# A change to a kernel

A Trainium2 kernel in raw Bass. Each change is traced through the code before it is run; then its result is given, and at the end why.

## The inputs

The reference program's inputs, by name, type and shape:

~~~text
x: float32 [4, 512, 256]
ctx_2048: float32 [4, 1601, 512]
mask_BxS2_if0: int32 [4, 1601]
L0_xattn_W_in: float32 [256, 256]
L0_xattn_b_in: float32 [256]
L0_xattn_g_res: float32 [256]
L0_xattn_g_init: float32 [512]
L0_ffn_gate_w: float32 [256, 8]
L0_ffn_w1: float32 [8, 256, 1024]
L0_ffn_w3: float32 [8, 256, 1024]
L0_ffn_w2: float32 [8, 1024, 256]
~~~

## The kernel

This version passes the check below. Parts that the changes do not touch are left out, as marked.

~~~python
import math
from contextlib import ExitStack
import numpy as np
import concourse.bass as bass
from concourse import mybir
P = 128
B, S, D = 4, 512, 256
S2, CD = 1601, 512
E, F = 8, 1024
T = B * S
TPB = S // P
PAIRS = TPB // 2
KD, KF = D // P, F // P
HALF = F // 2
EPS_LN, EPS_RMS, EPS_LOGP = 1e-5, 1e-5, 1e-3
# ... lines 16 to 26 stand in the diff
def build(nc, x, ctx, lens, w_in, b_in, g_res, g_init, gate_w, w1, w3, w2, out):
    f32, f32r, bf16 = mybir.dt.float32, mybir.dt.float32r, mybir.dt.bfloat16
    i32, u8, u32 = mybir.dt.int32, mybir.dt.uint8, mybir.dt.uint32
    ALU, ACT, AX = mybir.AluOpType, mybir.ActivationFunctionType, mybir.AxisListType
    ds = bass.ds
    logp = np.float32(-EPS_LOGP)
    dt = np.float32(-np.log(-np.expm1(logp)))
    a, c = float(np.exp(-dt)), float(np.exp(logp))
    decay = [c * a ** k for k in range(P) if c * a ** k >= float(np.finfo(np.float32).tiny)]
    stack = ExitStack()
    with stack:
        def sb(name, shape, dtype, on=stack):
            return on.enter_context(nc.sbuf_tensor(name, shape, dtype))
        def sem(name):
            return stack.enter_context(nc.semaphore(name))
        z_dram = nc.dram_tensor("z_rows", (T + P, D), f32, kind="Internal").ap()
        depool_dram = [nc.dram_tensor(f"depool_rows{b}", (S, D), f32, kind="Internal").ap() for b in range(B)]
# ... lines 44 to 49 left out
        ids_f = sb("ids_f", [P, T // P + 1], f32)
        neg_half = sb("neg_half", [P, 2 * TPB], f32)
        win = sb("win", [P, KD, D], f32)
        gres = sb("gres", [P, KD], f32)
        gate = sb("gate", [P, KD, E], f32)
        ginit = sb("ginit", [P, D], f32)
        bin_ = sb("bin", [P, D], f32)
        zeros = sb("zeros", [P, D], f32)
        UP = 2 * KD * F
        RAW = UP + KF * D
        raw = sb("raw", [P, 2, RAW], f32)
        raw_up = raw[:, :, 0:UP].rearrange("p s (m k f) -> p s m k f", m=2, k=KD)
        raw_dn = raw[:, :, UP:RAW].rearrange("p s (k d) -> p s k d", k=KF)
        raw_chunk = raw[:, :, :].rearrange("p s (m c) -> p (s m) c", m=3)
        with ExitStack() as early:
            batch = sb("batch", [P, 4, TPB, D], f32, early)
# ... lines 66 to 68 left out
            hi_idx, hi_w = (lists[:, a:a + N_LIST * v * TABLE].rearrange("p (n v c) -> p n v c", v=v, c=TABLE)
                            for a, v in ((0, 2), (N_LIST * 2 * TABLE, 3)))
        hT = sb("hT", [P, 2, 2, KF, P], f32r)
        hT_hi, hT_lo = hT[:, 0], hT[:, 1]
        gact = sb("gact", [P, F], f32)
        hmul = sb("hmul", [P, F], f32)
        dep, hp = (t[:, :].rearrange("p (j d) -> p j d", d=D) for t in (gact, hmul))
        with ExitStack() as early:
            sb("first_slot", [P, 2, RAW], f32, early)
            x_all = sb("x_all", [P, B * TPB, D], f32, early)
            ctx_sb = sb("ctx_sb", [P, 2, TPB, CD], f32, early)
            z = sb("z", [P, 2, TPB, D], f32, early)
            onehot_lo = sb("onehot_lo", [P, 2, CH, P], bf16, early)
# ... lines 82 to 84 left out
            hi_eq = early_rows[:, 0:N_LIST * TABLE].rearrange("p (n c) -> p n c", c=TABLE)
            startm = early_rows[:, N_LIST * TABLE:N_LIST * (TABLE + 2 * E)].bitcast(f32)\
# ... lines 87 to 90 left out
        dn_hi, dn_lo = (split[:, :, n, UP:RAW].rearrange("p s (k d) -> p s k d", k=KF) for n in range(2))
# ... lines 92 to 120 left out
        number = sb("number", [P, TABLE], f32)
        unused = sb("unused", [P, TABLE], f32)
# ... lines 123 to 125 left out
        idx_all = sb("idx_all", [P, TABLE], i32)
        w_all = sb("w_all", [P, TABLE], f32)
        NBC = B * CH
        with ExitStack() as early:
            ln_i = sb("ln_i", [P, B, CH], i32, early)
            ln_f = sb("ln_f", [P, 4, B, CH], f32, early)
            keep = sb("keep", [P, 4 * NBC], f32, early)
            ln_s = sb("ln_s", [P, 4, B, CH], f32, early)
            ln_c = sb("ln_c", [P, 4, NBC], i32, early)
            ln_t = sb("ln_t", [P, NBC], i32, early)
# ... lines 136 to 142 stand in the diff
        plugi = sb("plugi", [P, B * TPB], i32)
        n_i = sb("n_i", [P, E], i32)
        nblk = sb("nblk", [P, E], f32)
        cum = sb("cum", [P, E], f32)
        start = sb("start", [P, E], f32)
        stepm = sb("stepm", [P, 4, E], f32)
# ... lines 149 to 152 left out
        word = sb("word", [P, 1], f32)
        table = sb("table", [1, TABLE], i32)
        blocks_i = sb("blocks_i", [1, 1], i32)
# ... lines 156 to 158 left out
        xblk = sb("xblk", [P, 2, D], f32)
        xT_hi = sb("xT_hi", [P, 2, KD, P], f32r)
        xT_lo = sb("xT_lo", [P, 2, KD, P], f32r)
        yblk = sb("yblk", [P, 2, D], f32)
        iota_i = yblk[:, 0, 0:P].bitcast(i32)
        ids_i = yblk[:, 1, 0:T // P + 1].bitcast(i32)
        bank = [stack.enter_context(nc.psum_tensor(f"bank{n}", [P, HALF], f32)) for n in range(8)]
# ... lines 166 to 172 left out
        p_idx = bank[7][:, 256:256 + 2 * TABLE]
        p_w = bank[5][:, 0:3 * TABLE]
        p_word = bank[4][0:1, 0:TABLE]
        p_win = bank[2]
        p_gate, p_lin = [bank[0], bank[2]], [bank[1], bank[3]]
        p_hT = bank[4:6]
        p_xT = bank[6][:, 0:D]
        p_y = bank[7][:, 0:D]
        names = """lens_in small_in consts keep_ready bytes_ready iota_ready wT_ready scan_ready prefix_ready
            carry_step onehot_ready count_ready bmask_ready plugmm_ready plug_ready gw_ready pad_ready
            ids_ready base_step affine_step sq_ready st1_ready mv1_ready vin_ready rs_ready nb1_ready
            hn_ready tn_ready hnT_ready hp_ready depmm_ready dep_ready hmm_ready xd_ready x1_ready
            st2_ready mv2_ready vin2_ready rs2_ready nb2_ready z_ready tz_ready zT_ready logit_mm
            logit_ready top_ready topi_ready topf_ready gap_ready egap_ready den_ready
            wts_ready oh_ready picked_ready rank_mm posf_ready posm_ready rank_ready
            lohot_ready hi_step tile_step part_step list_mm idx_step fields_ready word_ready word_mm
# ... lines 189 to 195 stand in the diff
        ctx_in = [sem(f"ctx_in{b}") for b in range(B)]
        dep_rows = [sem(f"dep_rows{b}") for b in range(B)]
# ... lines 198 to 203 stand in the diff
        def raw_load(eng, e, slot, signal, parts=(0, 1, 2)):
            for m in parts:
                to = raw_dn[:, ds(slot, 1)] if m == 2 else raw_up[:, ds(slot, 1), m]
                eng.dma_start(to, (w1, w3, w2)[m][ds(e, 1)].rearrange("o (k p) n -> p (o k) n", p=P))\
                   .then_inc(signal, 16)
        def step_word(eng, i):
            entry, top = table[0:1, ds(i, 1)], (3 << CHUNK_BIT) - 1
            if eng is nc.tensor:
                return eng.value_load(entry).with_bounds(min_val=0, max_val=top)
            return eng.value_load(entry, min_val=0, max_val=top)
        def expert(word):
            return word & (E - 1)
        def chunk_of(word):
            return (word >> CHUNK_BIT).with_bounds(min_val=0, max_val=2)
        def expert_before(word):
            return (word >> PREV_BIT) & (E - 1)
# ... lines 220 to 233 stand in the diff
        def at_end(eng, blocks, drain):
            with eng.If(blocks & 1):
                drain(blocks - 1, 0)
            with eng.If((blocks + 1) & 1):
                drain(blocks - 1, 1)
        def split_hi(act, raw3, m):
            act.activation(split_chunk[:, ds(raw3 * 2 + m, 1)], raw_chunk[:, ds(raw3 + m, 1)], ACT.Copy)\
               .then_inc(s["hi_ready"], 1)
        def split_lo(dve, e, raw3, m, signal="lo_ready"):
            dve.wait_ge(s["hi_ready"], e * 3 + m + 1)
            dve.tensor_tensor(split_chunk[:, ds(raw3 * 2 + m + 3, 1)], raw_chunk[:, ds(raw3 + m, 1)],
                              split_chunk[:, ds(raw3 * 2 + m, 1)].bitcast(f32), ALU.subtract)\
               .then_inc(s[signal], 1)
        @block.sync
        def _(sp):
            sp.wait_ge(s["keep_ready"], 1)
            sp.dma_start(ln_i[0:FULL, :, :], lens[:, 0:FULL * CH].rearrange("b (p c) -> p b c", c=CH))\
              .then_inc(s["lens_in"], 16)
            sp.dma_start(ln_i[FULL:FULL + 1, :, 0:S2 - FULL * CH],
                         lens[:, FULL * CH:S2].unsqueeze(0)).then_inc(s["lens_in"], 16)
            def load_ctx(b):
                sp.dma_start(ctx_sb[:, b % 2], ctx[b, 0:S, :].rearrange("(j p) d -> p j d", p=P))\
                  .then_inc(ctx_in[b], 16)
            def load_x(b):
                sp.dma_start(x_all[:, b * TPB:(b + 1) * TPB, :], x[b].rearrange("(j p) d -> p j d", p=P))\
# ... lines 259 to 261 left out
            sp.dma_start(ginit[:, :], g_init[0:D].unsqueeze(0).broadcast_to([P, D])).then_inc(s["small_in"], 16)
            sp.dma_start(bin_[:, :], b_in.unsqueeze(0).broadcast_to([P, D])).then_inc(s["small_in"], 16)
            sp.dma_start(win[:, :, :], w_in.rearrange("(k p) n -> p k n", p=P)).then_inc(s["small_in"], 16)
            with nc.allow_non_contiguous_dma(reason="256 elements"):
                sp.dma_start(gres[:, :], g_res.rearrange("(k p) -> p k", p=P)).then_inc(s["small_in"], 16)
            sp.dma_start(gate[:, :, :], gate_w.rearrange("(k p) n -> p k n", p=P)).then_inc(s["small_in"], 16)
# ... lines 268 to 271 left out
            sp.wait_ge(s["pad_ready"], 1)
            sp.dma_start(z_dram[T:T + P, :], zeros[:, :]).then_inc(s["z_rows"], 16)
            parts = [(e, m) for e in range(2) for m in range(3)]
            for k in range(B + 2):
                if k >= 2:
                    b = k - 2
                    sp.wait_ge(s["x1_ready"], PAIRS * (b + 1))
                    sp.dma_start(out[b * S:(b + 1) * S, :].rearrange("(j p) d -> p j d", p=P),
                                 x_all[:, b * TPB:(b + 1) * TPB, :]).then_inc(s["x1_rows"], 16)
                if k + 2 < B:
                    sp.wait_ge(s["hp_ready"], TPB * (k + 1))
                    sp.wait_ge(s["sq_ready"], TPB * (k + 1))
                    load_ctx(k + 2)
                if k < B:
                    sp.wait_ge(s["dep_ready"], PAIRS * (k + 1))
                    sp.dma_start(depool_dram[k].rearrange("(j p) d -> p j d", p=P), dep)\
                      .then_inc(dep_rows[k], 16)
                if k >= 2:
                    sp.wait_ge(s["z_ready"], TPB * (b + 1))
                    sp.dma_start(z_dram[b * S:(b + 1) * S, :].rearrange("(j p) d -> p j d", p=P), z[:, b % 2])\
                      .then_inc(z_out[b], 16)
                for e, m in parts[max(k - 1, 0):k] if k < B + 1 else parts[k - 1:]:
                    raw_load(sp, e, e, s["raw_ready"] if e else s["raw_first"], (m,))
            sp.wait_ge(s["lo_first"], 3)
            sp.wait_ge(s["raw_ready"], RAW_SEM)
# ... lines 297 to 303 stand in the diff
                    settle(sp)
# ... lines 305 to 311 stand in the diff
            pool.memset(tri[:, :], 1.0).then_inc(s["affine_step"], 1)
            pool.memset(decayT[:, :], 0.0).then_inc(s["affine_step"], 1)
            pool.iota(iota_i, pattern=[[1, P]], base=0, channel_multiplier=0).then_inc(s["affine_step"], 1)
            pool.iota(ids_i, pattern=[[P, T // P + 1]], base=1, channel_multiplier=1)\
                .then_inc(s["affine_step"], 1)
            pool.memset(neg_half[:, :], -0.5).then_inc(s["affine_step"], 1)
# ... lines 318 to 321 left out
                               base=0, pattern=[[1, P]], channel_multiplier=-1).then_inc(s["consts"], 1)
            for k, v in enumerate(decay):
                if k:
                    pool.wait_ge(s["affine_step"], 6 + k)
                pool.affine_select(out=decayT[:, :], in_=decayT[:, :], compare_op=ALU.not_equal, fill=v,
                                   base=-k, pattern=[[1, 2 * P]], channel_multiplier=-1)\
# ... lines 328 to 336 stand in the diff
            def gather(b):
                pool.wait_ge(s["plug_ready"], 1)
                pool.wait_ge(dep_rows[b], 16)
                if b >= 2:
                    pool.wait_ge(s["xd_ready"], b - 1)
                for j in range(TPB):
                    n = b * TPB + j
                    pool.indirect_dma_start(dg[:, b % 2, j, :], None, depool_dram[b][:, :],
# ... lines 345 to 363 left out
            half = slice(0, B * TPB)
            pool.tensor_tensor(hi_idx[:, half, 1, :], hi_eq[:, half, :],
                               tiles_b[:, half].unsqueeze(2).broadcast_to([P, B * TPB, TABLE]), ALU.mult)\
                .then_inc(s["tile_step"], 1)
            split_lo(pool, 0, 0, 2, "lo_first")
            def block_rows(i, q):
                pool.wait_ge(s["gidx_ready"], i + 1)
                settle(pool)
                pool.indirect_dma_start(xblk[:, q, :], None, z_dram[:, :],
# ... lines 373 to 379 stand in the diff
                                        yblk[:, q, :], None, compute_op=ALU.add).then_inc(s["added_rows"], 16)
            pool.wait_ge(s["z_rows"], 16)
            for b in range(B):
                pool.wait_ge(z_out[b], 16)
            pool.wait_ge(s["sq_ready"], B * TPB)
            block_rows(0, 0)
            block_rows(1, 1)
            blocks = block_count(pool)
            pool.wait_ge(s["table_ready"], 1)
            pool.wait_ge(s["xT_done"], 1)
            block_rows(2, 0)
            pool.wait_ge(s["x1_rows"], 16 * B)
# ... lines 392 to 406 stand in the diff
                pool.wait_ge(blk_in[q], ((blocks + 4 - q) >> 1) * 16)
                settle(pool)
        @block.scalar
        def _(act):
            def squares(b):
                act.wait_ge(ctx_in[b], 16)
                for j in range(TPB):
                    n = b * TPB + j
                    if n >= 2:
                        act.wait_ge(s["sq_ready"], n - 1)
                    act.activation(xblk[:, n % 2, :].bitcast(bf16), ctx_sb[:, b % 2, j, :], ACT.Square,
# ... lines 418 to 426 left out
            def transposed_first(b):
                if b >= 2:
                    act.wait_ge(s["hmm_ready"], TPB * (b - 1))
                for n in range(PAIRS):
                    act.wait_ge(s["tn_ready"], b * TPB + 2 * n + 2)
                    act.activation(pair(hnT[b % 2], n), pT[n][:, :], ACT.Copy)\
# ... lines 433 to 441 left out
            def transposed_second(b):
                if b >= 1:
                    act.wait_ge(s["logit_mm"], b)
                for n in range(PAIRS):
                    act.wait_ge(s["tz_ready"], b * TPB + 2 * n + 2)
                    act.activation(pair(zT, n), pT[n][:, :], ACT.Copy)\
# ... lines 448 to 473 left out
            split_hi(act, 0, 2)
            act.wait_ge(s["table_ready"], 1)
            act.wait_ge(s["x1_rows"], 16 * B)
            for b in range(B):
                act.wait_ge(z_out[b], 16)
            def xT(i, q):
# ... lines 480 to 488 stand in the diff
                   .then_inc(s[f"silu{half}_done"], 1)
            def y(i, q):
                act.wait_ge(s["y_done"], i + 1)
                act.wait_ge(s["added_rows"], OUT_INIT + 16 * (i - 1))
# ... lines 493 to 505 stand in the diff
                    raw3 = ((e + 1) & 1) * 3
                    split_hi(act, raw3, chunk_of(word))
# ... lines 508 to 522 stand in the diff
            at_end(act, blocks, drain)
        @block.vector
        def _(dve):
            dve.memset(ln_i[:, :, :], 0).then_inc(s["keep_ready"], 1)
            dve.memset(keep[:, :], 1.0).then_inc(s["keep_ready"], 1)
            dve.wait_ge(s["keep_ready"], 2)
            dve.memset(keep[:, :].rearrange("p (n c) -> p n c", c=CH)[:, :, 0:1], 0.0).then_inc(s["keep_ready"], 1)
            dve.memset(zeros[:, :], 0.0).then_inc(s["pad_ready"], 1)
            dve.memset(base[:, :], 0.0).then_inc(s["base_step"], 1)
            dve.memset(ones[:, :], 1.0).then_inc(s["bf16_ready"], 1)
            dve.memset(ones_b[:, :], 1.0).then_inc(s["bf16_ready"], 1)
# ... lines 534 to 537 left out
            dve.tensor_scalar(iota_m8[:, :], iota_f[:, 0:TPB], -8.0, None, ALU.add).then_inc(s["iota_ready"], 1)
            for n, value in enumerate((1, 1 << PREV_BIT, F_CHUNK, F_W2, F_W3, F_LOAD, F_RUN, 1 << CHUNK_BIT)):
# ... lines 540 to 547 left out
            def lengths():
# ... lines 549 to 553 left out
                dve.tensor_tensor_scan(ln_s[:, :, :, :].rearrange("p k b c -> p (k b c)"), keep[:, :],
                                       ln_f[:, :, :, :].rearrange("p k b c -> p (k b c)"), 0.0, ALU.mult, ALU.add)\
                   .then_inc(s["scan_ready"], 1)
                dve.wait_ge(s["prefix_ready"], 1)
                dve.tensor_tensor(ln_c[:, :, :].rearrange("p k (b c) -> p (k b) c", c=CH),
                                  ln_s[:, :, :, :].rearrange("p k b c -> p (k b) c"),
                                  p_prefix.unsqueeze(2).broadcast_to([P, 4 * B, CH]), ALU.add)\
                   .then_inc(s["carry_step"], 1)
                n = 1
                for k in range(4):
# ... lines 564 to 567 left out
                    if k < 3:
# ... lines 569 to 571 left out
                        dve.tensor_tensor(ln_c[:, k + 1, :], ln_c[:, k + 1, :], ln_t[:, :], ALU.add)\
# ... lines 573 to 576 left out
                dve.scalar_tensor_tensor(low, ln_b[:, 1, :], 256.0, ln_b[:, 0, :], ALU.mult, ALU.add)\
                   .then_inc(s["carry_step"], 1)
                dve.scalar_tensor_tensor(high, ln_b[:, 3, :], 256.0, ln_b[:, 2, :], ALU.mult, ALU.add)\
# ... lines 580 to 583 left out
                dve.tensor_scalar(idx, low, float(S - 1), None, ALU.add).then_inc(s["carry_step"], 1)
# ... lines 585 to 592 left out
                dve.tensor_tensor(ok, ok0, ok1, ALU.add).then_inc(s["carry_step"], 1)
                dve.tensor_copy(low, lo_i).then_inc(s["carry_step"], 1)
                dve.wait_ge(s["carry_step"], n + 11)
                dve.scalar_tensor_tensor(hif, ok, -8.0, hi_i, ALU.mult, ALU.add).then_inc(s["carry_step"], 1)
# ... lines 597 to 611 left out
            def plugs_end():
                dve.wait_ge(s["plugmm_ready"], 1)
                dve.tensor_scalar(plugf[:, :, :].rearrange("p b j -> p (b j)"), p_plug, -1.0, 0.0, ALU.add, ALU.max)\
# ... lines 615 to 618 left out
            def stats_first(b):
# ... lines 620 to 628 left out
                dve.tensor_scalar(vin[:, 0:TPB], sumsq[:, b % 2, :], 1.0 / CD, EPS_RMS, ALU.mult, ALU.add)\
                   .then_inc(s["vin_ready"], 1)
                dve.wait_ge(s["mv1_ready"], TPB * (b + 1))
                dve.tensor_scalar(vin[:, TPB:2 * TPB], mv1[:, :, 1], 1.0 + EPS_RMS, EPS_LN * EPS_RMS,
                                  ALU.mult, ALU.add).then_inc(s["vin_ready"], 1)
            def norm_first(b):
# ... lines 635 to 644 left out
                for j in range(TPB):
                    dve.scalar_tensor_tensor(hp[:, j, :], ctx_sb[:, b % 2, j, 0:D], rs[:, b % 2, j:j + 1],
                                             ginit[:, :], ALU.mult, ALU.mult).then_inc(s["hp_ready"], 1)
            def depooled(b):
                if b >= 1:
                    dve.wait_ge(dep_rows[b - 1], 16)
                for n in range(PAIRS):
                    dve.wait_ge(s["depmm_ready"], b * TPB + 2 * n + 2)
                    dve.tensor_tensor(dep[:, 2 * n:2 * n + 2, :], pD[n][:, :].rearrange("p (j d) -> p j d", d=D),
                                      bin_[:, :].unsqueeze(1).broadcast_to([P, 2, D]), ALU.add)\
                       .then_inc(s["dep_ready"], 1)
            def second(b):
# ... lines 657 to 659 left out
                dve.tensor_tensor(flat, flat, dg[:, b % 2].rearrange("p j d -> p (j d)"), ALU.add)\
# ... lines 661 to 663 left out
                for n in range(PAIRS):
                    dve.wait_ge(s["hmm_ready"], b * TPB + 2 * n + 2)
                    dve.tensor_tensor(pair(xb, n), pair(xb, n), pH[n][:, :], ALU.add).then_inc(s["x1_ready"], 1)
# ... lines 667 to 675 left out
                dve.tensor_scalar(vin2[:, :], mv2[:, :, 1], EPS_LN, None, ALU.add).then_inc(s["vin2_ready"], 1)
# ... lines 677 to 680 left out
            def route(b):
# ... lines 682 to 689 left out
                dve.tensor_tensor(gap[:, :], top[:, :, 1], top[:, :, 0], ALU.subtract).then_inc(s["gap_ready"], 1)
# ... lines 691 to 695 left out
                tiles = slice(b * TPB, (b + 1) * TPB)
# ... lines 697 to 701 left out
                dve.tensor_tensor(picked[:, :, :], oh[:, 0, tiles], oh[:, 1, tiles], ALU.add)\
                   .then_inc(s["picked_ready"], 1)
            def places(b):
                tiles = slice(b * TPB, (b + 1) * TPB)
                dve.wait_ge(s["egap_ready"], b + 1)
                dve.tensor_scalar(den[:, :], egap[:, :], 1.0, None, ALU.add).then_inc(s["den_ready"], 1)
# ... lines 708 to 714 left out
                dve.tensor_tensor(posf[:, :, :], p_rank.rearrange("p (j e) -> p j e", e=E),
                                  base[:, :].unsqueeze(1).broadcast_to([P, TPB, E]), ALU.add)\
                   .then_inc(s["posf_ready"], 1)
                dve.wait_ge(s["posf_ready"], b + 1)
                dve.tensor_tensor(base[:, :], base[:, :], p_total, ALU.add).then_inc(s["base_step"], 1)
# ... lines 720 to 725 left out
                dve.tensor_reduce(blk[:, :, tiles], posm[:, :, :, :], AX.X, ALU.add).then_inc(s["rank_ready"], 1)
# ... lines 727 to 733 left out
            def place_rows(b):
                tiles = slice(b * TPB, (b + 1) * TPB)
# ... lines 736 to 741 left out
            def scale_win():
                dve.wait_ge(s["small_in"], 16 * 5)
                dve.wait_ge(s["wT_ready"], 1)
                for k in range(KD):
                    dve.tensor_scalar(win[:, k, :], p_win[:, k * D:(k + 1) * D], gres[:, k:k + 1], None, ALU.mult)\
# ... lines 747 to 788 left out
            count = [0]
            def tbl(ins):
                count[0] += 1
                ins.then_inc(s["tbl_step"], 1)
                dve.wait_ge(s["tbl_step"], count[0])
            dve.wait_ge(s["base_step"], 1 + B)
            dve.wait_ge(s["bf16_ready"], 14)
            tbl(dve.tensor_scalar(n_i[:, :], base[:, :], float(P - 1), None, ALU.add))
            tbl(dve.tensor_scalar(n_i[:, :], n_i[:, :], 7, None, ALU.logical_shift_right))
            tbl(dve.tensor_scalar(nblk[:, :], n_i[:, :], 1.0, None, ALU.max))
            tbl(dve.tensor_tensor_scan(cum[:, :], ones[:, 0:E], nblk[:, :], 0.0, ALU.mult, ALU.add))
            tbl(dve.tensor_tensor(start[:, :], cum[:, :], nblk[:, :], ALU.subtract))
# ... lines 801 to 804 left out
            tbl(dve.tensor_reduce(blk_v, startm, AX.X, ALU.add))
            tbl(dve.tensor_tensor(blk_v, blk_v, rank_hi[:, :, :].rearrange("p r j -> p (r j)"), ALU.add))
# ... lines 807 to 809 left out
            halves = [slice(r * B * TPB, (r + 1) * B * TPB) for r in range(2)]
            full3 = [P, B * TPB, TABLE]
            for r, half in enumerate(halves):
                dve.tensor_tensor(hi_eq[:, half, :], iota_f[:, 0:TABLE].unsqueeze(1).broadcast_to(full3),
# ... lines 814 to 816 left out
                dve.tensor_scalar(hi_idx[:, half, 0, :], hi_eq[:, half, :], ids_f[:, 0:1], None, ALU.mult)\
                   .then_inc(s["hi_step"], 1)
                if r == 1:
                    dve.tensor_tensor(hi_idx[:, half, 1, :], hi_eq[:, half, :],
                                      tiles_b[:, half].unsqueeze(2).broadcast_to(full3), ALU.mult)\
# ... lines 822 to 824 left out
            for n in range(3):
# ... lines 826 to 828 left out
                if n < 2:
                    dve.wait_ge(s["part_step"], 2 * n + 1)
                    dve.tensor_tensor(rests[n + 1], rests[n], w_parts[:, n, :], ALU.subtract)\
                       .then_inc(s["part_step"], 1)
            dve.wait_ge(s["list_mm"], 1)
            dve.tensor_copy(number[:, :], p_idx[:, 0:TABLE]).then_inc(s["idx_step"], 1)
            dve.wait_ge(s["idx_step"], 1)
            dve.scalar_tensor_tensor(number[:, :], p_idx[:, TABLE:2 * TABLE], float(P), number[:, :],
                                     ALU.mult, ALU.add).then_inc(s["idx_step"], 1)
            dve.wait_ge(s["idx_step"], 2)
            dve.scalar_tensor_tensor(unused[:, :], number[:, :], 0.0, ids_f[:, B * TPB:B * TPB + 1]
                                     .broadcast_to([P, TABLE]), ALU.is_equal, ALU.mult).then_inc(s["idx_step"], 1)
            dve.wait_ge(s["idx_step"], 3)
            dve.scalar_tensor_tensor(idx_all[:, :], number[:, :], -1.0, unused[:, :], ALU.add, ALU.add)\
               .then_inc(s["idx_ready"], 1)
            dve.wait_ge(s["idx_ready"], 1)
            dve.tensor_copy(gidx[:, :], idx_all[:, 0:2]).then_inc(s["gidx_ready"], 2)
            dve.tensor_copy(blocks_i[:, :], cum[0:1, E - 1:E]).then_inc(s["blocks_ready"], 1)
            at = ids_f[:, 0:1]
            done, last_, done_blocks, done_before = (stepm[:, n, :] for n in range(4))
            dve.tensor_scalar(done, cum[:, :], at, None, ALU.is_lt).then_inc(s["fields_ready"], 1)
# ... lines 850 to 856 stand in the diff
            dve.wait_ge(s["fields_ready"], 5)
            e_, last_, before_, e_before = (steps[:, n:n + 1] for n in range(4))
            j_, low6, low4, two_ = (low[:, n:n + 1] for n in range(4))
            f_e, f_before, f_chunk, f_w2, f_w3, f_load, f_run, f_m = (fields[:, n:n + 1] for n in range(8))
            dve.scalar_tensor_tensor(j_, at, 1.0, before_, ALU.subtract, ALU.subtract).then_inc(s["fields_ready"], 1)
            dve.tensor_scalar(f_e, e_, float(E - 1), None, ALU.min).then_inc(s["fields_ready"], 1)
# ... lines 863 to 865 left out
            dve.tensor_scalar(f_run, cum[:, E - 1:E], at, None, ALU.is_ge).then_inc(s["fields_ready"], 1)
# ... lines 867 to 872 left out
            dve.scalar_tensor_tensor(two_, j_, 2.0, f_w2, ALU.is_equal, ALU.add).then_inc(s["fields_ready"], 1)
# ... lines 874 to 878 left out
            dve.tensor_reduce(word[:, :], fields[:, :], AX.X, ALU.add).then_inc(s["word_ready"], 1)
# ... lines 880 to 887 left out
            def weights_out():
                dve.wait_ge(s["list_mm"], 2)
                dve.tensor_copy(w_all[:, :], p_w[:, 2 * TABLE:3 * TABLE]).then_inc(s["idx_ready"], 1)
                for n in (1, 0):
                    dve.wait_ge(s["idx_ready"], 3 - n)
                    dve.tensor_tensor(w_all[:, :], w_all[:, :], p_w[:, n * TABLE:(n + 1) * TABLE], ALU.add)\
                       .then_inc(s["idx_ready"], 1)
            def xT(i, q):
                dve.wait_ge(s["xThi_ready"], i + 1)
                dve.tensor_tensor(xT_lo[:, q].rearrange("p k t -> p (k t)"), p_xT,
                                  xT_hi[:, q].bitcast(f32).rearrange("p k t -> p (k t)"), ALU.subtract)\
                   .then_inc(s["xTlo_ready"], 1)
# ... lines 900 to 915 stand in the diff
            def meta(i, q):
                dve.wait_ge(s["idx_ready"], 4)
                dve.wait_ge(s["added_rows"], OUT_INIT + 16 * (i - 1))
# ... lines 919 to 935 stand in the diff
                    split_lo(dve, e + 1, raw3, chunk_of(word))
                    with dve.If(word & F_W2):
                        with dve.If(word & F_W3):
                            split_lo(dve, e + 1, raw3, 1)
                        split_lo(dve, e + 1, raw3, 2)
            dve.wait_ge(s["table_ready"], 1)
            dve.wait_ge(s["x1_rows"], 16 * B)
            for b in range(B):
                dve.wait_ge(z_out[b], 16)
            dve.wait_ge(s["lo_first"], 3)
            dve.sem_inc(s["lo_ready"], 3)
            xT(0, 0)
            next_index(2, 0, 1)
# ... lines 949 to 955 stand in the diff
            at_end(dve, blocks, drain)
        @block.tensor
        def _(pe):
            def prefix():
                pe.wait_ge(s["consts"], 2)
                pe.wait_ge(s["scan_ready"], 1)
                pe.matmul(p_prefix, tri[:, :], ln_s[:, :, :, CH - 1].rearrange("p k b -> p (k b)"),
                          start=True, stop=True).then_inc(s["prefix_ready"], 1)
            def boundaries(b):
                pe.wait_ge(s["onehot_ready"], b + 2)
# ... lines 966 to 981 left out
            def transposes(src, j, signal):
                for k in range(KD):
                    mm = pe.transpose(pT[j // 2][:, (j % 2) * D + k * P:(j % 2) * D + (k + 1) * P],
                                      src[:, j, k * P:(k + 1) * P], ident[:, :])
                mm.then_inc(signal, 1)
            def first(b):
# ... lines 988 to 991 left out
                for j in range(TPB):
                    pe.wait_ge(s["hp_ready"], b * TPB + j + 1)
                    acc = pD[j // 2][:, (j % 2) * D:(j % 2 + 1) * D]
# ... lines 995 to 1005 left out
            def through_win(b):
# ... lines 1007 to 1010 left out
                for j in range(TPB):
                    pe.wait_ge(s["hnT_ready"], b * PAIRS + j // 2 + 1)
                    for k in range(KD):
                        mm = pe.matmul(pH[j // 2][:, (j % 2) * D:(j % 2 + 1) * D],
# ... lines 1015 to 1052 left out
            for k in range(KD):
                for m in range(KD):
                    mm = pe.transpose(p_win[:, k * D + m * P:k * D + (m + 1) * P], win[:, m, k * P:(k + 1) * P],
# ... lines 1056 to 1083 left out
            pe.matmul(p_word, word[:, :], ident[:, 0:TABLE], start=True, stop=True).then_inc(s["word_mm"], 1)
# ... lines 1085 to 1089 left out
            def xT(i, q, half):
                pe.wait_ge(blk_in[q], 16 * (half + 1))
                for k in range(KD):
                    mm = pe.transpose(p_xT[:, k * P:(k + 1) * P], xblk[:, q, k * P:(k + 1) * P], ident[:, :])
                mm.then_inc(s["xT_done"], 1)
            def up(slot, q, part):
                def weights(t, k):
                    return [t[:, ds(slot, 1), m, k, part * HALF:(part + 1) * HALF].rearrange("p o f -> p (o f)")
                            for m in range(2)]
                for k in range(KD):
# ... lines 1100 to 1142 stand in the diff
            over_steps(pe, step)
            at_end(pe, blocks, drain)
_INS = ["x", "ctx_2048", "mask_BxS2_if0", "L0_xattn_W_in", "L0_xattn_b_in", "L0_xattn_g_res", "L0_xattn_g_init",
        "L0_ffn_gate_w", "L0_ffn_w1", "L0_ffn_w3", "L0_ffn_w2"]
def kernel(**inputs):
    import numpy as _np
    import concourse.bacc as _bacc
    from concourse import mybir as _mybir
    from concourse.bass_utils import run_bass_kernel_spmd as _run
    nc = _bacc.Bacc("TRN2", target_bir_lowering=False, num_devices=1)
    arrays, args = {}, []
# ... lines 1154 to 1157 left out
    args.append(nc.dram_tensor("out_0", (T + P, D), _mybir.dt.float32, kind="ExternalOutput").ap())
    build(nc, *args)
    r = _run(nc, [arrays], core_ids=[0])
    return r.results[0]["out_0"][0:T].reshape(B, S, D)
~~~

## The check

Each version is built for the chip and then run in the instruction-level simulator with its race detector on. The run must end, and the outputs must be finite and agree with the reference within bounds. A version can fail by a data race, a semaphore race, a deadlock, NaN or inf, wrong values, a read of memory that it has not written, or a refusal by the build. The simulator fills memory that was never written with NaN and refuses most reads of bytes that still belong to an earlier tile.

## Change 1, to the kernel above

~~~diff
--- before.py
+++ after.py
@@ -16,11 +16,14 @@
 BLOCKS = (2 * T + E * (P - 1) + E - 1) // P
 assert BLOCKS == 39
 STEP_PAIRS = BLOCKS // 2
-TABLE = 1 + 2 * STEP_PAIRS + 3
+TABLE = 2 + 2 * STEP_PAIRS + 3
+Q = 32
+NQ = P // Q
+EXCHANGE = 16 * NQ * NQ
 PREV_BIT = 3
 F_CHUNK, F_W2, F_W3, F_LOAD, F_RUN = (1 << n for n in range(6, 11))
 CHUNK_BIT = 11
-OUT_INIT = 32
+OUT_INIT = 48
 CH = -(-S2 // P)
 FULL = S2 // CH
 RAW_SEM = 48
@@ -136,7 +139,10 @@
             ln_b = sb("ln_b", [P, 4, NBC], i32, early)
             ln_v = sb("ln_v", [P, 8, NBC], f32, early)
             ln_p = sb("ln_p", [P, 3, NBC], i32, early)
-        dg = sb("dg", [P, 2, TPB, D], f32)
+        with ExitStack() as early:
+            dg = sb("dg", [P, 2, TPB, D], f32, early)
+        swap_in = sb("swap_in", [P, 2, NQ, KF, Q], f32)
+        swap_out = sb("swap_out", [P, 2, NQ, KF, Q], f32)
         onehot_hi = sb("onehot_hi", [P, NBC, TPB], bf16)
         bmask = sb("bmask", [P, B, TPB], bf16)
         plugf = sb("plugf", [P, B, TPB], f32)
@@ -189,7 +195,7 @@
             blocks_ready bf16_ready idx_ready z_rows tbl_step table_ready
             raw_first raw_ready hi_ready lo_first lo_ready x1_rows added_rows
             up0_done up1_done silu0_done silu1_done h0_done h1_done th0_done th1_done
-            hT0hi_ready hT0lo_ready hT1hi_ready hT1lo_ready xT_done xThi_ready xTlo_ready
+            swap_ready hThi_ready hTlo_ready drainhi_ready drainlo_ready xT_done xThi_ready xTlo_ready
             gidx_ready meta_ready y_done y_ready settled_pool settled_sp""".split()
         s = {n: sem(n) for n in names}
         x_in = [sem(f"x_in{b}") for b in range(B)]
@@ -198,6 +204,7 @@
         dg_in = [sem(f"dg_in{b}") for b in range(B)]
         z_out = [sem(f"z_out{b}") for b in range(B)]
         blk_in = [sem(f"blk_in{q}") for q in range(2)]
+        swapped = [sem(f"swapped{q}") for q in range(2)]
         block = stack.enter_context(nc.Block())
         def pair(t, n):
             return t[:, 2 * n:2 * n + 2, :].rearrange("p j d -> p (j d)")
@@ -220,14 +227,17 @@
         def settle(eng):
             eng.sem_inc(s[f"settled_{'pool' if eng is nc.gpsimd else 'sp'}"], 1)
         def over_steps(eng, body):
-            body(0, 0, 0, step_word(eng, 0))
+            for i in range(2):
+                body(i, i, 0, step_word(eng, i))
             with eng.Fori(0, STEP_PAIRS) as pair:
-                word = step_word(eng, pair * 2 + 1)
+                word = step_word(eng, pair * 2 + 2)
                 with eng.If(word & F_RUN):
-                    body(pair * 2 + 1, 1, pair, word)
-                    word = step_word(eng, pair * 2 + 2)
+                    body(pair * 2 + 2, 0, pair + 1, word)
+                    word = step_word(eng, pair * 2 + 3)
                     with eng.If(word & F_RUN):
-                        body(pair * 2 + 2, 0, pair + 1, word)
+                        body(pair * 2 + 3, 1, pair + 1, word)
+        def after(i, n):
+            return not isinstance(i, int) or i >= n
         def block_count(eng):
             eng.wait_ge(s["blocks_ready"], 1)
             return eng.value_load(blocks_i[:, :], min_val=E, max_val=BLOCKS)
@@ -297,7 +307,17 @@
             sp.wait_ge(s["xT_done"], 1)
             raw_load(sp, 2, 0, s["raw_ready"])
             sp.wait_ge(s["table_ready"], 1)
+            def exchange(i, q):
+                sp.wait_ge(s["swap_ready"], 2 * (i + 1))
+                if after(i, 2):
+                    sp.wait_ge(s["hTlo_ready"], i - 1)
+                    settle(sp)
+                for a in range(NQ):
+                    for b in range(NQ):
+                        sp.dma_start(swap_out[b * Q:(b + 1) * Q, q, a], swap_in[a * Q:(a + 1) * Q, q, b])\
+                          .then_inc(swapped[q], 16)
             def step(i, q, half, word):
+                exchange(i, q)
                 with sp.If(word & F_LOAD):
                     e = expert(word).with_bounds(min_val=0, max_val=E - 4)
                     sp.wait_ge(s["lo_ready"], e * 3 + 6)
@@ -305,7 +325,11 @@
                     sp.wait_ge(s["raw_ready"], RAW_SEM * (e + 2))
                     settle(sp)
                     raw_load(sp, e + 3, (e + 1) & 1, s["raw_ready"])
+            blocks = block_count(sp)
             over_steps(sp, step)
+            for q in range(2):
+                sp.wait_ge(swapped[q], ((blocks + 1 - q) >> 1) * EXCHANGE)
+                settle(sp)
         @block.gpsimd
         def _(pool):
             pool.memset(ident[:, :], 0.0).then_inc(s["affine_step"], 1)
@@ -328,9 +352,8 @@
                     .then_inc(s["affine_step"], 1)
             def pad_out():
                 pool.wait_ge(s["pad_ready"], 1)
-                for n in range(2):
-                    pool.dma_start(out[T + n * P // 2:T + (n + 1) * P // 2, :], zeros[0:P // 2, :])\
-                        .then_inc(s["added_rows"], OUT_INIT // 2)
+                for a, n in ((0, P // 2), (P // 2, P // 4), (P * 3 // 4, P // 4)):
+                    pool.dma_start(out[T + a:T + a + n, :], zeros[0:n, :]).then_inc(s["added_rows"], 16)
             def pow1(b):
                 pool.wait_ge(s["vin_ready"], 2 * (b + 1))
                 pool.tensor_tensor(rs[:, b % 2], vin[:, :], neg_half[:, :], ALU.pow).then_inc(s["rs_ready"], 1)
@@ -373,7 +396,7 @@
                                         bass.IndirectOffsetOnAxis(ap=gidx[:, q:q + 1], axis=0))\
                     .then_inc(blk_in[q], 16)
             def add_rows(i, q):
-                pool.wait_ge(s["y_ready"], i + 2)
+                pool.wait_ge(s["y_ready"], i + 3)
                 pool.wait_ge(s["added_rows"], OUT_INIT + 16 * i)
                 settle(pool)
                 pool.indirect_dma_start(out[:, :], bass.IndirectOffsetOnAxis(ap=itok[:, q:q + 1], axis=0),
@@ -392,15 +415,19 @@
             def step(i, q):
                 pool.wait_ge(s["xT_done"], i + 2)
                 block_rows(i + 3, 1 - q)
-                if not isinstance(i, int):
-                    add_rows(i - 1, 1 - q)
+                if after(i, 2):
+                    add_rows(i - 2, q)
+            def drain(i, q):
+                add_rows(i - 1, 1 - q)
+                add_rows(i, q)
             step(0, 0)
+            step(1, 1)
             with pool.Fori(0, STEP_PAIRS) as pair:
-                with pool.If(step_word(pool, pair * 2 + 1) & F_RUN):
-                    step(pair * 2 + 1, 1)
-                    with pool.If(step_word(pool, pair * 2 + 2) & F_RUN):
-                        step(pair * 2 + 2, 0)
-            at_end(pool, blocks, add_rows)
+                with pool.If(step_word(pool, pair * 2 + 2) & F_RUN):
+                    step(pair * 2 + 2, 0)
+                    with pool.If(step_word(pool, pair * 2 + 3) & F_RUN):
+                        step(pair * 2 + 3, 1)
+            at_end(pool, blocks, drain)
             pool.wait_ge(s["added_rows"], OUT_INIT + blocks * 16)
             settle(pool)
             for q in range(2):
@@ -480,9 +507,14 @@
                 act.wait_ge(s["xT_done"], i + 1)
                 act.activation(xT_hi[:, q], p_xT, ACT.Copy).then_inc(s["xThi_ready"], 1)
             def hT(i, q, half):
-                act.wait_ge(s[f"th{half}_done"], i + 1)
-                act.activation(hT_hi[:, q, half * KF // 2:(half + 1) * KF // 2], p_hT[half][:, :], ACT.Copy)\
-                   .then_inc(s[f"hT{half}hi_ready"], 1)
+                act.wait_ge(swapped[q], EXCHANGE * half)
+                act.activation(hT_hi[:, q].rearrange("p k (a t) -> p a k t", a=NQ), swap_out[:, q], ACT.Copy)\
+                   .then_inc(s["hThi_ready"], 1)
+            def hT_last(i, q, part):
+                act.wait_ge(s[f"th{part}_done"], 1)
+                ks = slice(part * KF // 2, (part + 1) * KF // 2)
+                act.activation(hT_hi[:, q, ks], p_hT[part][:, :], ACT.Copy)\
+                   .then_inc(s["drainhi_ready"], 1)
             def silu(i, half):
                 act.wait_ge(s[f"up{half}_done"], i + 1)
                 act.activation(gact[:, half * HALF:(half + 1) * HALF], p_gate[half][:, :], ACT.Silu)\
@@ -493,13 +525,13 @@
                 act.wait_ge(s["meta_ready"], i + 1)
                 act.activation(yblk[:, q, :], p_y, ACT.Copy, scale=wtok[:, q:q + 1]).then_inc(s["y_ready"], 1)
             def step(i, q, half, word):
-                later = not isinstance(i, int) or i > 0
                 silu(i, 0)
-                if later:
-                    hT(i - 1, 1 - q, 1)
                 xT(i + 1, 1 - q)
                 silu(i, 1)
-                hT(i, q, 0)
+                if after(i, 1):
+                    hT(i - 1, 1 - q, half + q)
+                if after(i, 2):
+                    y(i - 2, q)
                 with act.If(word & F_CHUNK):
                     e = expert(word)
                     act.wait_ge(s["raw_ready"], RAW_SEM * (e + 1))
@@ -508,15 +540,16 @@
                     with act.If(word & F_W2):
                         with act.If(word & F_W3):
                             split_hi(act, raw3, 1)
-                        if later:
-                            act.wait_ge(s["y_done"], i)
+                            if after(i, 1):
+                                act.wait_ge(s["y_done"], i)
                         split_hi(act, raw3, 2)
-                if later:
-                    y(i - 1, 1 - q)
             def drain(i, q):
-                hT(i, q, 1)
+                hT_last(i, q, 0)
+                hT_last(i, q, 1)
+                hT(i - 1, 1 - q, (i + 1) >> 1)
+                y(i - 1, 1 - q)
                 y(i, q)
-            act.sem_inc(s["y_ready"], 1)
+            act.sem_inc(s["y_ready"], 2)
             blocks = block_count(act)
             xT(0, 0)
             over_steps(act, step)
@@ -850,7 +883,7 @@
             dve.tensor_scalar(last_, cum[:, :], at, None, ALU.is_equal).then_inc(s["fields_ready"], 1)
             dve.scalar_tensor_tensor(done_blocks, cum[:, :], at, nblk[:, :], ALU.is_lt, ALU.mult)\
                .then_inc(s["fields_ready"], 1)
-            dve.tensor_scalar(done_before, cum[:, :], -1.0, at, ALU.subtract, ALU.is_lt)\
+            dve.tensor_scalar(done_before, cum[:, :], -2.0, at, ALU.subtract, ALU.is_lt)\
                .then_inc(s["fields_ready"], 1)
             dve.wait_ge(s["fields_ready"], 4)
             dve.tensor_reduce(steps[:, :], stepm[:, :, :], AX.X, ALU.add).then_inc(s["fields_ready"], 1)
@@ -900,16 +933,27 @@
             def h(i, part):
                 cols = slice(part * HALF, (part + 1) * HALF)
                 dve.wait_ge(s[f"silu{part}_done"], i + 1)
-                if not isinstance(i, int) or i > 0:
-                    dve.wait_ge(s[f"th{part}_done"], i)
                 dve.tensor_tensor(hmul[:, cols], gact[:, cols], p_lin[part][:, :], ALU.mult)\
                    .then_inc(s[f"h{part}_done"], 1)
-            def hT(i, q, part):
+            def turn(i, q, half, part):
+                dve.wait_ge(s[f"h{part}_done"], i + 1)
+                if after(i, 2):
+                    dve.wait_ge(swapped[q], EXCHANGE * half)
                 ks = slice(part * KF // 2, (part + 1) * KF // 2)
-                dve.wait_ge(s[f"hT{part}hi_ready"], i + 1)
+                dve.transpose(swap_in[:, q, :, ks, :].rearrange("p b k t -> p k b t"),
+                              hmul[:, part * HALF:(part + 1) * HALF].rearrange("p (k b t) -> p k b t", b=NQ, t=Q))\
+                   .then_inc(s["swap_ready"], 1)
+            def hT(i, q, signal="hTlo_ready"):
+                dve.wait_ge(s["hThi_ready"], i + 1)
+                dve.tensor_tensor(hT_lo[:, q].rearrange("p k (a t) -> p a k t", a=NQ), swap_out[:, q],
+                                  hT_hi[:, q].bitcast(f32).rearrange("p k (a t) -> p a k t", a=NQ), ALU.subtract)\
+                   .then_inc(s[signal], 1)
+            def hT_last(i, q, part):
+                dve.wait_ge(s["drainhi_ready"], part + 1)
+                ks = slice(part * KF // 2, (part + 1) * KF // 2)
                 dve.tensor_tensor(hT_lo[:, q, ks].rearrange("p k t -> p (k t)"), p_hT[part][:, :],
                                   hT_hi[:, q, ks].bitcast(f32).rearrange("p k t -> p (k t)"), ALU.subtract)\
-                   .then_inc(s[f"hT{part}lo_ready"], 1)
+                   .then_inc(s["drainlo_ready"], 1)
             def next_index(i, q, half):
                 dve.wait_ge(blk_in[q], 16 * half)
                 dve.tensor_copy(gidx[:, q:q + 1], idx_all[:, ds(i, 1)]).then_inc(s["gidx_ready"], 1)
@@ -919,17 +963,18 @@
                 dve.tensor_copy(wtok[:, q:q + 1], w_all[:, ds(i, 1)])
                 dve.tensor_copy(itok[:, q:q + 1], idx_all[:, ds(i, 1)]).then_inc(s["meta_ready"], 1)
             def step(i, q, half, word):
-                later = not isinstance(i, int) or i > 0
                 h(i, 0)
-                if later:
-                    hT(i - 1, 1 - q, 1)
-                    meta(i - 1, 1 - q)
                 xT(i + 1, 1 - q)
+                turn(i, q, half, 0)
                 next_index(i + 3, 1 - q, half + q + 1)
-                if not later:
+                if not after(i, 1):
                     weights_out()
                 h(i, 1)
-                hT(i, q, 0)
+                turn(i, q, half, 1)
+                if after(i, 1):
+                    hT(i - 1, 1 - q)
+                if after(i, 2):
+                    meta(i - 2, q)
                 with dve.If(word & F_CHUNK):
                     e = expert(word)
                     raw3 = ((e + 1) & 1) * 3
@@ -949,7 +994,10 @@
             weight_rows(0)
             weight_rows(1)
             def drain(i, q):
-                hT(i, q, 1)
+                hT_last(i, q, 0)
+                hT_last(i, q, 1)
+                hT(i - 1, 1 - q, "drainlo_ready")
+                meta(i - 1, 1 - q)
                 meta(i, q)
             blocks = block_count(dve)
             over_steps(dve, step)
@@ -1100,43 +1148,41 @@
                     mm = three((p_gate[part][:, :], p_lin[part][:, :]), xT_hi[:, q, k, :], xT_lo[:, q, k, :],
                                weights(up_hi, k), weights(up_lo, k), k == 0, k == KD - 1)
                 mm.then_inc(s[f"up{part}_done"], 1)
-            def hT(i, part):
+            def hT_last(i, part):
                 pe.wait_ge(s[f"h{part}_done"], i + 1)
                 for k in range(KF // 2):
                     f0 = (part * KF // 2 + k) * P
                     mm = pe.transpose(p_hT[part][:, k * P:(k + 1) * P], hmul[:, f0:f0 + P], ident[:, :])
                 mm.then_inc(s[f"th{part}_done"], 1)
-            def down(i, q, e, slot, by_halves=False):
-                if by_halves:
-                    pe.wait_ge(s["hT0lo_ready"], i + 1)
-                    pe.wait_ge(s["y_ready"], i + 1)
-                else:
-                    pe.wait_ge(s["hT1lo_ready"], i + 1)
+            def down(i, q, e, slot, ready, count):
+                pe.wait_ge(ready, count)
+                pe.wait_ge(s["y_ready"], i + 2)
                 pe.wait_ge(s["lo_ready"], e * 3 + 3)
                 for k in range(KF):
-                    if by_halves and k == KF // 2:
-                        pe.wait_ge(s["hT1lo_ready"], i + 1)
                     w_hi, w_lo = ([t[:, ds(slot, 1), k, :].rearrange("p o d -> p (o d)")] for t in (dn_hi, dn_lo))
                     mm = three((p_y,), hT_hi[:, q, k, :], hT_lo[:, q, k, :], w_hi, w_lo, k == 0, k == KF - 1)
                 mm.then_inc(s["y_done"], 1)
             def step(i, q, half, word):
-                later = not isinstance(i, int) or i > 0
                 slot = word & 1
                 pe.wait_ge(s["xTlo_ready"], i + 1)
                 pe.wait_ge(s["lo_ready"], expert(word) * 3 + 2)
+                if after(i, 1):
+                    pe.wait_ge(s["h0_done"], i)
                 up(slot, q, 0)
-                if not later:
+                if not after(i, 1):
                     lists(p_w, hi_w, (8, 11))
-                if later:
-                    hT(i - 1, 1)
                 xT(i + 1, 1 - q, half + q)
+                if after(i, 1):
+                    pe.wait_ge(s["h1_done"], i)
                 up(slot, q, 1)
-                hT(i, 0)
-                if later:
-                    down(i - 1, 1 - q, expert_before(word), (word >> PREV_BIT) & 1)
+                if after(i, 2):
+                    down(i - 2, q, expert_before(word), (word >> PREV_BIT) & 1, s["hTlo_ready"], i - 1)
             def drain(i, q):
-                hT(i, 1)
-                down(i, q, E - 1, (E - 1) & 1, by_halves=True)
+                hT_last(i, 0)
+                hT_last(i, 1)
+                word = step_word(pe, i + 1)
+                down(i - 1, 1 - q, expert_before(word), (word >> PREV_BIT) & 1, s["drainlo_ready"], 3)
+                down(i, q, E - 1, (E - 1) & 1, s["drainlo_ready"], 3)
             pe.wait_ge(s["table_ready"], 1)
             blocks = block_count(pe)
             xT(0, 0, 0)
~~~

### Trace

1. The hunks, in order.
 - Constants: `TABLE` 42 to 43, new `Q`=32, `NQ`=4, `EXCHANGE`=256; `OUT_INIT` 32 to 48.
 - SBUF: `dg` becomes early; `swap_in` and `swap_out` are added.
 - Semaphores: four hT names go, five arrive, plus `swapped[2]`.
 - `over_steps`: two static steps, then pairs from i=2; `after` is new.
 - SP: `exchange` with 16 DMAs per step, and a final wait.
 - Pool: three pad DMAs; adds lag two steps.
 - ACT: `hT` reads `swap_out`; `hT_last` only at drain; `y(i-2)`; `y_ready` preset to 2.
 - DVE: `done_before` shift of 2; `turn`, `hT`, `hT_last`, `meta(i-2)`.
 - PE: waits on `h*_done`, `down(i-2)`, new drain with `step_word(pe, i + 1)`.

2. Table size and indices. `STEP_PAIRS`=19, so steps are 0, 1 and 2..39; at most 39 blocks run, so the last i is 38. `next_index(i+3)` reads column 41 < 43. The drain reads word `blocks` ≤ 39. `p_idx` takes 86 of its 256 fp32 columns; `p_w` takes 129. All closes.

3. Does `expert_before` name the expert of i-2? `at` is p+1. `done_before` is cum+2 < i+1, so cum ≤ i-2, which counts experts finished at block i-2. For the drain word at index `blocks`, it gives block blocks-2 = i-1, the one `down(i - 1, ...)` needs. Correct.

4. Space and overlay. `dg` is 2·4·256·4 = 8192 bytes; `swap_in` is 2·4·8·32·4 = 8192 and takes its place; `swap_out` adds 8192. The printed large buffers come to about 197 KiB after the change: raw 48, split region 96, hT 16, gact and hmul 8, swap 16, xblk/xT/yblk 8, win/ginit/bin/zeros 5. The small ones are partly left out, so no total can be closed; the usable figure is 208 KiB, and nothing shown passes it. The old `ln_*` group is 6864 bytes (NBC=52), all under `swap_in`. `dg`'s last reader is DVE in `second`; DVE later waits `x1_rows` 16·B, which follows `x1_ready` of every batch. The first `turn` comes after that.

5. Data layout. `turn` transposes 32x32 blocks: swap_in[a·32+t, b, k, j] = hmul[a·32+j, k·128+b·32+t]. The DMA copies partitions a·32.. block b to partitions b·32.. block a. So swap_out[b·32+t, a, k, j] holds token a·32+j, feature k·128+b·32+t. The ACT view `p k (a t) -> p a k t` places it at hT[b·32+t, k, a·32+j], the form `down` wants. The 32x32 DVE transpose is SBUF to SBUF by the Trainium skill's VectorE page. Operands have three free dims, and the two-source layout is named in the Trainium skill's page on DVE scalar operands as three 3-D patterns, so they fit if the partition is counted apart, as the SBUF page's operand form has it. That a 4-byte dtype is accepted, the Trainium skill does not say.

6. `swapped` counts. ACT at i=1 (q=1, half=0) waits swapped[0] ≥ 256: exchange 0. At i=2 (0,1): swapped[1] ≥ 256: exchange 1. At i=3 (1,1): swapped[0] ≥ 512: exchange 2. Drain i=8: swapped[1] ≥ 9>>1=4 rounds (1,3,5,7). Drain i=9: swapped[0] ≥ 5 rounds (0..8). All are full counts. Can the next round's increments meet them? Exchange i waits `hTlo_ready` i-1, so `hT(i-2)` has consumed the previous round. No mixing. SP's final wait for 8 blocks is 4 and 4 rounds, correct.

7. Reuse of the swap buffers. `turn(2, q=0, half=1)` waits swapped[0] ≥ 256, so the DMA reads of round 0 are over. `swap_out[q]` is overwritten only after the DVE subtraction, which follows ACT's copy by `hThi_ready`. Closed.

8. hmul reuse on DVE: `h(i,0)` overwrites what `turn(i-1,0)` read. Is there an order beyond queue order? `turn(i-1,1)` waits `h1_done` i, the completion of an instruction later than `turn(i-1,0)` in a strict FIFO. For `h(i,1)`, `turn(i,0)` waits `h0_done` i+1, later than `turn(i-1,1)`. The read-after-write h to turn has its own wait. It rests on FIFO completion within DVE, which leaves small doubt.

9. PSUM of the up projection. The old guard ran through the `h*_done` waits in PE's per-step `hT`. Now PE waits `h0_done` i before `up(...,0)` and `h1_done` i before `up(...,1)`, covering p_lin, and gact by way of `up*_done` and silu. After `lists`, banks 4 and 5 are touched by PE only at drain, long after `weights_out`.

10. hT slot reuse. ACT's `hT(i-1)` at step i overwrites what down(i-3) read; ACT's `y(i-3)` at step i-1 waited y_done i-2. Drain: `hT_last(i,q)` follows `y(i-2)`. The `hi_w` lists lie beneath hT; ACT's first hT needs swap_ready 2, hence `up1_done`, which PE issues after `lists`, and matmuls complete in order. Closed.

11. Preset counts. y_ready after y(j) is j+3; `add_rows(i)` waits i+3; `down(i)` waits i+2, meaning y(i-1) has read p_y. Drain: down(i-1) waits i+1, met by y(i-2). `meta(0)` and `y(0)` wait 32 with three pad DMAs of 16; formerly 16 with two. Could that be a wrong release? For the data of yblk, itok and wtok, which have no earlier add, nothing depends on which two landed; `add_rows(0)` waits all 48. Later y(j) waits for adds 0..j-2, which frees slot q.

12. Weight overwrites, single-block expert (F_W3) at step i. Chunk 2 for e+1 replaces e-1's down weights, and down(i-1) now runs in PE step i+1. ACT waits y_done i there. Is that a cycle? PE step i+1 needs lo_ready (e+1)·3+2: chunks 0 and 1, split before the wait. It needs xTlo i+2, h0 and h1 of step i, all earlier in DVE's step; gather i+2, issued in Pool step i-1; hTlo i and y_ready i+1, both before the F_CHUNK block. So down(i-1) runs and ACT goes on. With two blocks (F_W2 alone, j=1), the last down of e-1 is i-2, which y(i-2) already waited for. With three, it is older. At i=0 and for expert 1's slot no earlier expert's down weights were there.

13. SP order. Exchange i waits only on `turn(i)` and `hT(i-2)`; F_LOAD at step i waits on splits of DVE step i, which need only exchange i-1. No cycle. Descriptors per DMA are few.

14. Drain. drainlo collects three increments: two `hT_last` and `hT(i-1)`; hThi reaches i; drainhi is 1 then 2. PE issues both transposes before waiting, so ACT advances. Pool adds i-1, then i. The total is 48+16·blocks, as the final wait asks.

15. Weighing. No fault stands. The riskiest new access is the chunk-2 split over weights that down(i-1) still reads; `act.wait_ge(s["y_done"], i)` under F_W3 closes it without a cycle. Remaining doubt: the fp32 strided DVE transpose, the unseen part of the SBUF total, and the in-order reuse of hmul. The forecast is a pass.

Verdict before the run: it passes the check (chance of passing: 77 in 100).

### Result

The version failed with a data race.

~~~text
RaceCondition: Single-core race (core 0)
READ(hT) without proper synchronization with prior op WRITE(hT) which is Activation instruction #278, but this READ is only synchronized with Activation instructions through #277.
Prior Instruction I-1511 : ACT Activation wait:S[swapped1]>=R[Activation_tmp_1508] out=[dt.float32r@hT_set+1024:[[4096, 128], [32, 4], [128, 8], [1, 32]]] in=[dt.float32@swap_out_set+1024:[[2048, 128], [1, 1024]], 0, 1, 0] func=ActivationFunctionType.Copy  update:S[hThi_ready]++1
Current Instruction I-2835 : DVE TensorTensor wait:S[hThi_ready]>=R[DVE_tmp_2832] out=[dt.float32r@hT_set+3072:[[4096, 128], [32, 4], [128, 8], [1, 32]]] in=[dt.float32@swap_out_set+1024:[[2048, 128], [1, 1024]], dt.float32@hT_set+1024:[[4096, 128], [32, 4], [128, 8], [1, 32]]] op=AluOpType.subtract  update:S[drainlo_ready]++1
~~~

## Why change 1 failed

Another version passed the same check. Against the failing version (the hunks that bear on the fault; 6 others are left out):

~~~diff
--- before.py
+++ after.py
@@ -540,20 +541,19 @@
                     with act.If(word & F_W2):
                         with act.If(word & F_W3):
                             split_hi(act, raw3, 1)
-                            if after(i, 1):
-                                act.wait_ge(s["y_done"], i)
+                        if after(i, 1):
+                            act.wait_ge(s["y_done"], i)
                         split_hi(act, raw3, 2)
             def drain(i, q):
                 hT_last(i, q, 0)
                 hT_last(i, q, 1)
-                hT(i - 1, 1 - q, (i + 1) >> 1)
                 y(i - 1, 1 - q)
                 y(i, q)
             act.sem_inc(s["y_ready"], 2)
-            blocks = block_count(act)
+            less_two = blocks_less_two(act)
             xT(0, 0)
             over_steps(act, step)
-            at_end(act, blocks, drain)
+            at_end(act, less_two, drain)
         @block.vector
         def _(dve):
             dve.memset(ln_i[:, :, :], 0).then_inc(s["keep_ready"], 1)
@@ -943,11 +943,11 @@
                 dve.transpose(swap_in[:, q, :, ks, :].rearrange("p b k t -> p k b t"),
                               hmul[:, part * HALF:(part + 1) * HALF].rearrange("p (k b t) -> p k b t", b=NQ, t=Q))\
                    .then_inc(s["swap_ready"], 1)
-            def hT(i, q, signal="hTlo_ready"):
+            def hT(i, q):
                 dve.wait_ge(s["hThi_ready"], i + 1)
                 dve.tensor_tensor(hT_lo[:, q].rearrange("p k (a t) -> p a k t", a=NQ), swap_out[:, q],
                                   hT_hi[:, q].bitcast(f32).rearrange("p k (a t) -> p a k t", a=NQ), ALU.subtract)\
-                   .then_inc(s[signal], 1)
+                   .then_inc(s["hTlo_ready"], 1)
             def hT_last(i, q, part):
                 dve.wait_ge(s["drainhi_ready"], part + 1)
                 ks = slice(part * KF // 2, (part + 1) * KF // 2)
@@ -996,12 +996,11 @@
             def drain(i, q):
                 hT_last(i, q, 0)
                 hT_last(i, q, 1)
-                hT(i - 1, 1 - q, "drainlo_ready")
                 meta(i - 1, 1 - q)
                 meta(i, q)
-            blocks = block_count(dve)
+            less_two = blocks_less_two(dve)
             over_steps(dve, step)
-            at_end(dve, blocks, drain)
+            at_end(dve, less_two, drain)
         @block.tensor
         def _(pe):
             def prefix():
@@ -1181,13 +1180,13 @@
                 hT_last(i, 0)
                 hT_last(i, 1)
                 word = step_word(pe, i + 1)
-                down(i - 1, 1 - q, expert_before(word), (word >> PREV_BIT) & 1, s["drainlo_ready"], 3)
-                down(i, q, E - 1, (E - 1) & 1, s["drainlo_ready"], 3)
+                down(i - 1, 1 - q, expert_before(word), (word >> PREV_BIT) & 1, s["hTlo_ready"], i)
+                down(i, q, E - 1, (E - 1) & 1, s["drainlo_ready"], 2)
             pe.wait_ge(s["table_ready"], 1)
-            blocks = block_count(pe)
+            less_two = blocks_less_two(pe)
             xT(0, 0, 0)
             over_steps(pe, step)
-            at_end(pe, blocks, drain)
+            at_end(pe, less_two, drain)
 _INS = ["x", "ctx_2048", "mask_BxS2_if0", "L0_xattn_W_in", "L0_xattn_b_in", "L0_xattn_g_res", "L0_xattn_g_init",
         "L0_ffn_gate_w", "L0_ffn_w1", "L0_ffn_w3", "L0_ffn_w2"]
 def kernel(**inputs):
~~~

Block i-1 is copied and split twice. In the last step, i = blocks-1, both ACT and DVE already run `hT(i - 1, 1 - q, ...)`. ACT's `drain` then repeats `hT(i - 1, 1 - q, (i + 1) >> 1)`, and DVE's repeats `hT(i - 1, 1 - q, "drainlo_ready")`.

ACT's steps leave `hThi_ready` at blocks-1 = i, and the repeat raises it to i+1. DVE's repeat waits `hThi_ready` for (i-1)+1 = i, which the step's copy already met. Its latest order on ACT comes from `dve.wait_ge(s["drainhi_ready"], part + 1)` with part 1. That is the second `hT_last`, and it fits "through #277". The next ACT instruction is the repeated copy, #278, I-1511. The rule comes from the message: a read of what another engine wrote needs a wait that cannot be met before the prior write has completed.

The repair deletes both repeats. PE then waits `hTlo_ready` at i for block i-1 and `drainlo_ready` at 2 for block i. This is a cure, since the unordered write no longer exists.

By the code, the repeat copies unchanged `swap_out` bytes into `hT_hi` after the same `swapped` count (i=8 gives 4 both times, i=9 gives 5). This overlap should therefore leave a chip's values intact (not run), and only the checker objects.

The trace in hindsight. Step 14 went wrong: "drainlo collects three increments: two `hT_last` and `hT(i-1)`; hThi reaches i". It added up the semaphore that PE waits on, but did not recount `hThi_ready` through the last step and then the drain. ACT's step already contains `hT(i - 1, 1 - q, half + q)`. With 9 blocks, steps 1 to 8 give 8 increments and the drain gives a ninth, while DVE's drain waits for 8.

Step 6 had the evidence. Its "Drain i=8: swapped[1] ≥ 9>>1=4 rounds" is the same wait that step 8 makes with half 4 and q 0, so the drain's call was a repeat.

Step 10 checked the reuse of hT in the drain only for `hT_last(i,q)` and never for the second write to slot 1-q. That repeat also rewrites the `hT_hi` slot that DVE's step `hT(i-1)` reads. This pair is ordered by the printed waits: ACT's `y(i - 2, q)` waits `meta_ready`, which `meta(i - 2, q)` raises behind `hT(i - 1, 1 - q)` in DVE's in-order queue. A pair left open is the drain's read, which the message names.

To carry over. When a pipeline's lag changes and the drain is rewritten, list which block each stage handles in the last step and in the drain. A block handled twice leaves the consumer's i-based wait one increment short of the second write, even if the data are identical.
